# Weight sort moved from ScalarE to VectorE and GpSimd, and input-load completion counted per pair of slots

A Trainium2 kernel in Tile, reviewed for correctness before it was run.

## The reference

~~~python
import numpy as np
import jax
import jax.numpy as jnp
def _softmax(x, axis=-1):
    return jax.nn.softmax(x, axis=axis)
def _gelu(x):
    return jax.nn.gelu(x, approximate=True)
def _silu(x):
    return jax.nn.silu(x)
def _sigmoid(x):
    return jax.nn.sigmoid(x)
def _layernorm(x, axis=-1, eps=1e-05):
    m = jnp.mean(x, axis=axis, keepdims=True)
    v = jnp.var(x, axis=axis, keepdims=True)
    return (x - m) / jnp.sqrt(v + eps)
def _scatter_add(tgt, idx, src, axis=0):
    return tgt.at[idx].add(src)
def _segment_sum(src, seg, n):
    return jax.ops.segment_sum(src, seg, n)
kernel_name = 'mk_cond_resid_d1_seqx_r2_f87d8e'
def setup_inputs(seed: int=0):
    np.random.seed(seed)
    _w = jnp.asarray
    def _rec_inputs():
        import jax
        import jax.numpy as jnp
        _rk = jax.random.key(seed)
        x = -7.109e-05 + 0.9999 * jax.random.normal(jax.random.fold_in(_rk, 1), (128, 128, 1024), jnp.float32)
        _lenS = 128 - jax.random.randint(jax.random.fold_in(_rk, 7), (128,), 0, max(1, 128 // 4) + 1, jnp.int32)
        _lenS2 = 128 - jax.random.randint(jax.random.fold_in(_rk, 8), (128,), 0, max(1, 128 // 4) + 1, jnp.int32)
        itok_B_0_7 = jax.random.randint(jax.random.fold_in(_rk, 11), (128,), 0, 8, jnp.int32)
        return (x, itok_B_0_7)
    x, itok_B_0_7 = _rec_inputs()
    def _L0_cond_setup():
        import jax, jax.numpy as jnp
        import numpy as np
        B, C, D, T, N_SUBJECTS = (128, 128, 128, 1024, 8)
        key = jax.random.key(seed)
        kx, ks, kw = jax.random.split(key, 3)
        x = jax.random.normal(kx, (B, C, T), dtype=jnp.float32)
        subjects = jax.random.randint(ks, (B,), 0, N_SUBJECTS, dtype=jnp.int64)
        weights = jax.random.normal(kw, (N_SUBJECTS, C, D), dtype=jnp.float32) * (1.0 / C ** 0.5)
        return {'x': x, 'subjects': subjects, 'weights': weights}
    _L0_cond_all = _L0_cond_setup()
    _L0_cond_in = {k: v for k, v in _L0_cond_all.items() if k in ('weights',)}
    del _L0_cond_all
    return {'x': x, 'itok_B_0_7': itok_B_0_7, 'L0_cond_weights': _L0_cond_in['weights']}
def reference(x, itok_B_0_7, L0_cond_weights):
    import jax
    import jax.numpy as jnp
    def _L0_cond_ref(x, subjects, weights):
        import jax, jax.numpy as jnp
        import numpy as np
        B, C, D, T, N_SUBJECTS = (128, 128, 128, 1024, 8)
        w = weights[subjects]
        out = jnp.einsum('bct,bcd->bdt', x, w)
        return out
    x = x + _L0_cond_ref(x, itok_B_0_7, L0_cond_weights)
    return x
_drawn_inputs = setup_inputs
def setup_inputs(seed=0):
    import zlib
    import numpy as np
    out = dict(_drawn_inputs(seed))
    spreads = {}
    factors = {}
    for name, (base, spread) in spreads.items():
        noise = np.random.default_rng([zlib.crc32(name.encode()), seed]).standard_normal(out[name].shape)
        drawn = base * np.exp(spread * noise) if base else spread * noise
        out[name] = jnp.asarray(drawn.astype(out[name].dtype))
    for name, factor in factors.items():
        out[name] = (out[name] * factor).astype(out[name].dtype)
    return out
~~~

## The kernel before

This version passed the check below.

~~~python
from contextlib import ExitStack
import concourse.bass as bass
import concourse.tile as tile
from concourse import mybir
from concourse._compat import with_exitstack
F32 = mybir.dt.float32
I32 = mybir.dt.int32
ALU = mybir.AluOpType
H = 2
P = 2
R = 2
N = 512
IN = 8
OUT = 8
BEHIND = 3
EARLY = 8
LAST = 8
PAIR = 2
WHOLE = 12
DMA = 16
IDLE = 5
ROWS = 4
ALIGN = 4096
QUEUES = {mybir.EngineType.SP: "qSPDynamicHW", mybir.EngineType.Activation: "qActDynamicHW"}
def transfer(nc, engine, out, in_):
    later, nc._always_lower_symbolic_ap = nc._always_lower_symbolic_ap, False
    ins, outs = engine.lower_ap_dma(in_), engine.lower_ap_dma(out)
    nc._always_lower_symbolic_ap = later
    return engine.add_instruction(
        mybir.InstDMACopy(
            name=nc.get_next_instruction_name(),
            engine=engine.engine,
            ins=ins,
            outs=outs,
            mode="Copy",
            cce_op=ALU.bypass,
            queue=QUEUES[engine.engine],
        )
    )
@with_exitstack
def kernel_body(
    ctx: ExitStack,
    tc: tile.TileContext,
    x: bass.AP,
    subjects: bass.AP,
    weights: bass.AP,
    out: bass.AP,
):
    nc = tc.nc
    B, C, T = x.shape
    S, _, D = weights.shape
    A = C // R
    Q = P * H
    NT = B // Q
    NP = B // H
    SIZE = R * T
    def sbuf(name, *shape, dtype=F32):
        return ctx.enter_context(nc.sbuf_tensor(name, list(shape), dtype)).ap()
    ws = [sbuf(f"w{p}", C, 1, R * D) for p in range(P)]
    given, near, wrap = (sbuf(name, 1, B, dtype=I32) for name in ("given", "near", "wrap"))
    room = -(nc.sbuf_base + -nc.sbuf_base % 32) % ALIGN
    if room:
        sbuf("room", C, room // 4)
    x_in = sbuf("x_in", C, IN * SIZE)
    x_out = sbuf("x_out", C, OUT * P * SIZE)
    w_all = sbuf("w_all", C, S, R * D)
    w_raw = x_out[:A, (OUT * P - 1) * SIZE :]
    zeros = sbuf("zeros", C, N)
    index = sbuf("index", 1, B + Q, dtype=I32)
    ps = [ctx.enter_context(nc.psum_tensor(f"ps{p}", [C, R, T], F32)).ap() for p in range(P)]
    s_given = tc.alloc_semaphore("s_given")
    s_wall = tc.alloc_semaphore("s_wall")
    s_index = tc.alloc_semaphore("s_index")
    s_zeros = tc.alloc_semaphore("s_zeros")
    s_sort = tc.alloc_semaphore("s_sort")
    s_product = tc.alloc_semaphore("s_product")
    s_added = tc.alloc_semaphore("s_added")
    s_ready = tc.alloc_semaphore("s_ready")
    s_go = tc.alloc_semaphore("s_go")
    s_room = tc.alloc_semaphore("s_room")
    s_in = [tc.alloc_semaphore(f"s_in{k}") for k in range(IN)]
    s_out = [tc.alloc_semaphore(f"s_out{k}") for k in range(OUT)]
    stores = [(i, 1) for i in range(NT - WHOLE)]
    stores += [(i, PAIR) for i in range(NT - WHOLE, NT, PAIR)]
    counts = [0] * OUT
    stored = {}
    for i, n in stores:
        counts[i % OUT] += DMA
        stored[i] = counts[i % OUT]
    def load(j):
        at = j % IN * SIZE
        transfer(
            nc,
            nc.scalar,
            x_in[:, at : at + SIZE],
            x[j * H : (j + 1) * H].rearrange("h (b r) t -> (h b) (r t)", r=ROWS),
        ).then_inc(s_in[j % IN], DMA)
    def store(i, n):
        at = i % OUT * P * SIZE
        return transfer(
            nc,
            nc.sync,
            out[i * Q : (i + n) * Q].rearrange("(p h) (a r) t -> (h a) p (r t)", h=H, r=R),
            x_out[:, at : at + n * P * SIZE].rearrange("d (o f) -> d o f", o=1),
        )
    def subjects_of(i):
        _, subject = nc.values_load_multi_w_load_instructions(
            index[0:1, i] if isinstance(i, slice) else index[0:1, bass.ds(i * Q, Q)],
            engines=[mybir.EngineType.DVE],
            min_val=0,
            max_val=S - 1,
            skip_runtime_bounds_check_because="the index is clamped on the chip above",
        )
        return subject
    def place(p, subject):
        for h in range(H):
            copy = nc.vector.tensor_copy(
                ws[p][h * A : (h + 1) * A],
                w_all[h * A : (h + 1) * A, bass.ds(subject[p * H + h], 1), :],
            )
        copy.then_inc(s_go, 1)
    def multiply(k):
        p = k % P
        nc.tensor.wait_ge(s_go, 1).then_inc(s_go, -1)
        nc.tensor.wait_ge(s_ready, 1).then_inc(s_ready, -1)
        pieces = [(e, t) for e in range(R) for t in range(0, T, N)]
        for b in range(len(pieces)):
            for r in range(R):
                for h in range(H):
                    e, t = pieces[(b + 2 * h) % len(pieces)]
                    rows = slice(h * A, (h + 1) * A)
                    at = k * SIZE + r * T + t
                    mm = nc.tensor.matmul(
                        ps[p][rows, e, t : t + N],
                        ws[p][rows, 0, r * D + e * A : r * D + (e + 1) * A],
                        x_in[rows, at : at + N],
                        start=r == 0,
                        stop=r == R - 1,
                    )
        mm.then_inc(s_product, 1)
    def add(turn, p):
        nc.vector.wait_ge(s_product, 1).then_inc(s_product, -1)
        nc.vector.tensor_tensor(
            x_out[:, bass.ds(turn % OUT * (P * SIZE) + p * SIZE, SIZE)],
            ps[p].rearrange("d r t -> d (r t)"),
            x_in[:, bass.ds(turn % (IN // P) * (P * SIZE) + p * SIZE, SIZE)],
            ALU.add,
        ).then_inc(s_added, 1)
    def sort(engine, h):
        target = w_all[h * A : (h + 1) * A].rearrange("c s (r e a) -> c (s r) e a", r=R, e=R)
        source = w_raw.rearrange("c (g a e) -> c g e a", g=S * R, e=R)
        if engine is nc.scalar:
            engine.copy(target, source).then_inc(s_sort, 1)
        else:
            engine.tensor_copy(target, source).then_inc(s_sort, 1)
    with tc.tile_critical():
        nc.sync.dma_start(
            w_raw.rearrange("a (s f) -> a s f", s=S),
            weights.rearrange("s (a r) d -> a s (r d)", r=R),
        ).then_inc(s_wall, DMA)
        nc.sync.dma_start(given, subjects.rearrange("(o b) -> o b", o=1)).then_inc(s_given, DMA)
        nc.vector.memset(zeros, 0.0).then_inc(s_zeros, 1)
        nc.tensor.wait_ge(s_zeros, 1)
        for _ in range(IDLE):
            nc.tensor.matmul(ps[P - 1][:, R - 1, :N], zeros[:, :D], zeros, start=True, stop=True)
        nc.vector.memset(index[:, B:], 0).then_inc(s_index, 1)
        for j in range(IN):
            load(j)
        nc.scalar.wait_ge(s_wall, DMA)
        sort(nc.scalar, 1)
        for j in range(IN, NP):
            nc.scalar.wait_ge(s_added, j - IN + 1)
            load(j)
        nc.vector.wait_ge(s_wall, DMA)
        sort(nc.vector, 0)
        nc.vector.wait_ge(s_given, DMA)
        nc.vector.tensor_scalar(near, given, -S, S - 1, ALU.max, ALU.min).then_inc(s_index, 1)
        nc.vector.wait_ge(s_index, 2)
        nc.vector.tensor_scalar(wrap, near, 0, S, ALU.is_lt, ALU.mult).then_inc(s_index, 1)
        nc.vector.wait_ge(s_index, 3)
        nc.vector.tensor_tensor(index[:, :B], near, wrap, ALU.add).then_inc(s_index, 1)
        nc.gpsimd.wait_ge(s_zeros, 1).then_inc(s_room, OUT)
        for i in range(NT):
            if i - OUT in stored:
                n = 1 if i - OUT < NT - WHOLE else PAIR
                nc.gpsimd.wait_ge(s_out[i % OUT], stored[i - OUT]).then_inc(s_room, n)
            for j in range(i * P, (i + 1) * P):
                nc.gpsimd.wait_ge(s_in[j % IN], DMA * (j // IN + 1)).then_inc(s_ready, 1)
        for i, n in stores[:-1]:
            nc.sync.wait_ge(s_added, (i + n + (BEHIND if EARLY <= i < NT - LAST else 0)) * P)
            store(i, n).then_inc(s_out[i % OUT], DMA)
        nc.sync.wait_ge(s_added, NP)
        nc.vector.wait_ge(s_index, 4)
        nc.vector.wait_ge(s_sort, 2)
        subject = subjects_of(slice(0, Q))
        for p in range(P):
            place(p, subject)
        with nc.vector.Fori(0, NT) as turn:
            subject = subjects_of(turn + 1)
            nc.vector.wait_ge(s_room, 1).then_inc(s_room, -1)
            for p in range(P):
                add(turn, p)
                place(p, subject)
        with nc.tensor.Fori(0, NP // IN):
            for k in range(IN):
                multiply(k)
    with tc.tile_critical() as waits:
        for i, n in stores[:-1]:
            if i >= NT - OUT:
                nc.scalar.wait_ge(s_out[i % OUT], stored[i])
    last = store(*stores[-1])
    tc.add_manual_dep(
        last.ins,
        waits.name,
        mybir.DependencyInfo(mybir.DependencyClass.NoSync, mybir.DependencyReason.SCHED_ONLY),
        reason="the end of the program waits for it",
    )
_INS = ["x", "itok_B_0_7", "L0_cond_weights"]
_OUTS = [((128, 128, 1024), "float32")]
def kernel(**inputs):
    import numpy as _np
    import concourse.bacc as _bacc
    import concourse.tile as _tile
    from concourse import mybir as _mybir
    from concourse.bass_utils import run_bass_kernel_spmd as _run
    nc = _bacc.Bacc("TRN2", target_bir_lowering=False, num_devices=1)
    arrays, args = {}, []
    for name in _INS:
        a = _np.ascontiguousarray(inputs[name])
        arrays[f"in_{name}_dram"] = a
        args.append(nc.dram_tensor(f"in_{name}_dram", a.shape, _mybir.dt.from_np(a.dtype), kind="ExternalInput").ap())
    for i, (shape, dtype) in enumerate(_OUTS):
        dt = _mybir.dt.from_np(_np.dtype(dtype))
        args.append(nc.dram_tensor(f"out_{i}_dram", shape, dt, kind="ExternalOutput").ap())
    with _tile.TileContext(nc) as tc:
        kernel_body(tc, *args)
    r = _run(nc, [arrays], core_ids=[0])
    return r.results[0]["out_0_dram"]
~~~

## The change

The change frees the ScalarE queue of the one-time weight sort, so that it only issues input loads. VectorE now sorts the lower half and a quarter of the upper half, while GpSimd sorts the remaining `SHARE` subjects of the upper half. Input loads are counted on one semaphore per pair of slots, so GpSimd needs one wait per turn to release two products. The first load has its own semaphore `s_head`, so the first product can start without waiting for the second load.

~~~diff
--- before.py
+++ after.py
@@ -18,8 +18,9 @@
 PAIR = 2
 WHOLE = 12
 DMA = 16
 IDLE = 5
+SHARE = 6
 ROWS = 4
 ALIGN = 4096
 QUEUES = {mybir.EngineType.SP: "qSPDynamicHW", mybir.EngineType.Activation: "qActDynamicHW"}
 def transfer(nc, engine, out, in_):
@@ -77,9 +78,10 @@
     s_added = tc.alloc_semaphore("s_added")
     s_ready = tc.alloc_semaphore("s_ready")
     s_go = tc.alloc_semaphore("s_go")
     s_room = tc.alloc_semaphore("s_room")
-    s_in = [tc.alloc_semaphore(f"s_in{k}") for k in range(IN)]
+    s_head = tc.alloc_semaphore("s_head")
+    s_in = [tc.alloc_semaphore(f"s_in{k}") for k in range(IN // P)]
     s_out = [tc.alloc_semaphore(f"s_out{k}") for k in range(OUT)]
     stores = [(i, 1) for i in range(NT - WHOLE)]
     stores += [(i, PAIR) for i in range(NT - WHOLE, NT, PAIR)]
     counts = [0] * OUT
@@ -93,9 +95,9 @@
             nc,
             nc.scalar,
             x_in[:, at : at + SIZE],
             x[j * H : (j + 1) * H].rearrange("h (b r) t -> (h b) (r t)", r=ROWS),
-        ).then_inc(s_in[j % IN], DMA)
+        ).then_inc(s_in[j // P % (IN // P)] if j else s_head, DMA)
     def store(i, n):
         at = i % OUT * P * SIZE
         return transfer(
             nc,
@@ -145,15 +147,15 @@
             ps[p].rearrange("d r t -> d (r t)"),
             x_in[:, bass.ds(turn % (IN // P) * (P * SIZE) + p * SIZE, SIZE)],
             ALU.add,
         ).then_inc(s_added, 1)
-    def sort(engine, h):
-        target = w_all[h * A : (h + 1) * A].rearrange("c s (r e a) -> c (s r) e a", r=R, e=R)
-        source = w_raw.rearrange("c (g a e) -> c g e a", g=S * R, e=R)
-        if engine is nc.scalar:
-            engine.copy(target, source).then_inc(s_sort, 1)
-        else:
-            engine.tensor_copy(target, source).then_inc(s_sort, 1)
+    def sort(engine, h, first, last):
+        engine.tensor_copy(
+            w_all[h * A : (h + 1) * A, first:last].rearrange("c s (r e a) -> c (s r) e a", r=R, e=R),
+            w_raw[:, first * R * D : last * R * D].rearrange(
+                "c (g a e) -> c g e a", a=D // R, e=R
+            ),
+        ).then_inc(s_sort, 1)
     with tc.tile_critical():
         nc.sync.dma_start(
             w_raw.rearrange("a (s f) -> a s f", s=S),
             weights.rearrange("s (a r) d -> a s (r d)", r=R),
@@ -163,17 +165,17 @@
         nc.tensor.wait_ge(s_zeros, 1)
         for _ in range(IDLE):
             nc.tensor.matmul(ps[P - 1][:, R - 1, :N], zeros[:, :D], zeros, start=True, stop=True)
         nc.vector.memset(index[:, B:], 0).then_inc(s_index, 1)
-        for j in range(IN):
-            load(j)
-        nc.scalar.wait_ge(s_wall, DMA)
-        sort(nc.scalar, 1)
-        for j in range(IN, NP):
-            nc.scalar.wait_ge(s_added, j - IN + 1)
+        for j in range(NP):
+            if j >= IN:
+                nc.scalar.wait_ge(s_added, j - IN + 1)
             load(j)
         nc.vector.wait_ge(s_wall, DMA)
-        sort(nc.vector, 0)
+        sort(nc.vector, 0, 0, S)
+        sort(nc.vector, 1, SHARE, S)
+        nc.gpsimd.wait_ge(s_wall, DMA)
+        sort(nc.gpsimd, 1, 0, SHARE)
         nc.vector.wait_ge(s_given, DMA)
         nc.vector.tensor_scalar(near, given, -S, S - 1, ALU.max, ALU.min).then_inc(s_index, 1)
         nc.vector.wait_ge(s_index, 2)
         nc.vector.tensor_scalar(wrap, near, 0, S, ALU.is_lt, ALU.mult).then_inc(s_index, 1)
@@ -183,16 +185,20 @@
         for i in range(NT):
             if i - OUT in stored:
                 n = 1 if i - OUT < NT - WHOLE else PAIR
                 nc.gpsimd.wait_ge(s_out[i % OUT], stored[i - OUT]).then_inc(s_room, n)
-            for j in range(i * P, (i + 1) * P):
-                nc.gpsimd.wait_ge(s_in[j % IN], DMA * (j // IN + 1)).then_inc(s_ready, 1)
+            if i == 0:
+                nc.gpsimd.wait_ge(s_head, DMA).then_inc(s_ready, 1)
+                nc.gpsimd.wait_ge(s_in[0], DMA * (P - 1)).then_inc(s_ready, P - 1)
+            else:
+                k, turns = i % (IN // P), i // (IN // P) + 1
+                nc.gpsimd.wait_ge(s_in[k], DMA * (P * turns - (k == 0))).then_inc(s_ready, P)
         for i, n in stores[:-1]:
             nc.sync.wait_ge(s_added, (i + n + (BEHIND if EARLY <= i < NT - LAST else 0)) * P)
             store(i, n).then_inc(s_out[i % OUT], DMA)
         nc.sync.wait_ge(s_added, NP)
         nc.vector.wait_ge(s_index, 4)
-        nc.vector.wait_ge(s_sort, 2)
+        nc.vector.wait_ge(s_sort, 3)
         subject = subjects_of(slice(0, Q))
         for p in range(P):
             place(p, subject)
         with nc.vector.Fori(0, NT) as turn:
~~~

## The check

The check is the build for the chip, then a run in the instruction-level simulator with its race detector on. The run must end, and the outputs must be finite and agree with the reference within bounds. The ways it can end:

A. it passes
B. a data race: two accesses to the same memory (SBUF, PSUM or DRAM) that nothing orders, a PSUM bank conflict among them
C. a semaphore race: a wait that different increments can meet, or an increment or clear that is not ordered with a wait and can change what the wait sees
D. deadlock or hang: instructions wait on each other for ever, whether the build finds the cycle, the simulator stops, or the run times out
E. NaN or inf turns up in an output or on the way
F. wrong values: finite, but they differ from the reference by more than the check allows
G. a read of memory that was never written or still holds another tile's data, or an access out of bounds
H. the build refuses the kernel: no space, an operand or instruction that the hardware rules do not allow, or a check of the builder such as low-precision accumulation
I. the chip stops the program with an error

## The review, before the run

**Sort shapes.** For n subjects both views are `[64, 2n, 2, 64]`. The source has g = n·256/128 = 2n with `a=D//R` = 64, and the target has (s r) = 2n. The column mapping d = 2a+e → e·64+a is unchanged. The pieces cover lower 0:8, upper 6:8 and upper 0:6, with no gap or overlap.

**Sort ordering.** `w_raw` is read only after `wait_ge(s_wall, DMA)` on both engines. `s_sort` receives 2 + 1 increments and VectorE waits for 3, so all three are needed. `w_raw` aliases slot 7, p=1 of `x_out`. VectorE first overwrites it at turn 7, after `wait_ge(s_sort, 3)`, so that is safe.

**Legality.** The upper-half copies read partitions 0–63 and write 64–127, in SBUF only. ScalarE did the same shift before. The GpSimd form is new, but the starts are quadrant aligned and nothing touches PSUM.

**Progress.** GpSimd now waits for `s_wall` before it grants `s_room` and `s_ready`. That load depends on no other engine, so no cycle arises. `s_ready` gets 1 + 1 + 31·2 = 64 increments for 64 products.

**Slot reuse in `x_in`.** Load j waits for `s_added >= j - IN + 1`, so the add that last read the slot has finished. This is unchanged. `x_out`, `s_out`, the PSUM tiles and the index arithmetic are also unchanged.

**Load semaphores, turns 1 and later.** `s_in[1]` gets loads 2 and 3, and turn 1 waits for 32, so both must land in full. Loads 10 and 11 are issued after adds 2 and 3, which follow that wait. At turn 4 the wait on `s_in[0]` is 16·(2·2−1) = 48, from loads 1, 8 and 9. Loads 16 and 17 follow adds 8 and 9, and so follow that wait. These counts are exact.

**Load semaphores, turn 0.** This is the place that deserves the least trust. Load 0 goes to `s_head`; load 1 goes to `s_in[0]`. GpSimd runs `wait_ge(s_head, DMA).then_inc(s_ready, 1)`, then `wait_ge(s_in[0], DMA * (P - 1))`, which is 16.

Load 8 also increments `s_in[0]`, because 8 // 2 % 4 = 0. ScalarE issues it after `s_added >= 1`. The chain behind that is add 0, product 0, the first `s_ready` increment, then `s_head`. The other inputs to that chain (`s_go`, `s_sort`, the initial `s_room` grant) lie before the wait on `s_in[0]`. Nothing in it requires that GpSimd has passed the wait for 16, or that load 1 has landed.

So loads 1 and 8 may be in flight together on one semaphore while a wait for 16 is open. Fifteen engine completions of load 1 plus one of load 8 would meet it. Product 1 would then read slot 1 of `x_in` before all of it has landed.

Both loads share the ScalarE queue, but the Trainium skill's page "DMA: Bandwidth & Descriptors" says that completion is not FIFO per issuing engine. It also warns about exactly this wait when two DMAs in flight share a semaphore. The old code was safe: the next load on load 1's semaphore was load 9, and it followed add 1, hence the wait for load 1.

In simulated time load 1 almost surely lands first, since loads 2–7 are queued ahead of load 8 and product 0 must also finish. Values should therefore be right. The question is whether the race detector credits an order that only timing supplies. It might do so if it treats one queue as in-order, or if it merges GpSimd's second `s_ready` increment into the first PE wait.

**Numerics.** The fp32 copies and the matmul order are unchanged.

Chances: A 0.34, B 0.05, C 0.54, D 0.01, E 0.00, F 0.02, G 0.01, H 0.03, I 0.00.

Forecast: C

## The result

The version failed with a semaphore race.

~~~text
SemaphoreRace: Activation (I-76) increments semaphore 111:s_in0 from 16 to 32 and is not ordered after Pool (I-200)'s wait for it >= 16, which can be met by Activation (I-68) (incremented it to 16) and also by this update: on hardware the wait may pass after either.
~~~

## The repair

A later version passed the same check. Against the failing version:

~~~diff
--- before.py
+++ after.py
@@ -167,8 +167,8 @@
             nc.tensor.matmul(ps[P - 1][:, R - 1, :N], zeros[:, :D], zeros, start=True, stop=True)
         nc.vector.memset(index[:, B:], 0).then_inc(s_index, 1)
         for j in range(NP):
-            if j >= IN:
-                nc.scalar.wait_ge(s_added, j - IN + 1)
+            if j >= IN and j % P == 0:
+                nc.scalar.wait_ge(s_added, j - IN + P)
             load(j)
         nc.vector.wait_ge(s_wall, DMA)
         sort(nc.vector, 0, 0, S)
~~~

## Why

The fault lies in two lines of the change and one wait that was left as it was. The loads now signal with `.then_inc(s_in[j // P % (IN // P)] if j else s_head, DMA)`. With P = 2 and IN = 8 the index is j // 2 % 4, so load 1 and load 8 both increment `s_in[0]`; load 0 goes to `s_head`. Turn 0 on GpSimd waits in two steps, and the second is `nc.gpsimd.wait_ge(s_in[0], DMA * (P - 1)).then_inc(s_ready, P - 1)`, a wait for 16. ScalarE issues load 8 after `nc.scalar.wait_ge(s_added, j - IN + 1)`, which for j = 8 is `s_added >= 1`.

Follow what that guard proves. `s_added` reaches 1 with add 0, which needs product 0, which needs one `s_ready`. That one comes from the wait on `s_head`, so of turn 0's two load waits only that one is proved passed, and of the input loads only load 0 is proved landed. Neither the landing of load 1 nor the passing of the wait for 16 is in the chain. Load 8 may raise `s_in[0]` while that wait is still open.

The message fits. Pool I-200 is the wait for 16, and turn 0 has the only such wait on `s_in[0]`. I-68 takes the count to 16, so it is load 1. I-76 takes it from 16 to 32, so it is load 8. In the simulated run load 1's increment came first; the tool objects that nothing orders load 8's increment after the wait.

Later turns do not have the gap, because one wait there releases both products of the turn. Turn 1 waits for 32 on `s_in[1]`, and load 10 needs add 2, whose `s_ready` comes from that wait. At turn 4 the wait on `s_in[0]` is 48, and load 16 needs add 8, released by that same wait. Only turn 0 splits its release over two semaphores.

The repair makes ScalarE wait only before even loads, with `if j >= IN and j % P == 0:`, and for one add more: `nc.scalar.wait_ge(s_added, j - IN + P)`. Load 8 now needs `s_added >= 2`, hence add 1 and product 1. Product 0 has consumed the first `s_ready`, so product 1 needs the second, which GpSimd gives only after passing the wait for 16. Load 8 is therefore ordered after that wait, and load 1 has landed in full. This is a cure, since it adds the missing order on the machine itself.

The dropped waits before odd loads lose nothing. Load 9 needs add 1, that is `s_added >= 2`, and the wait before load 8, earlier in the same queue, already gives it. The same holds for every pair.

Had the waits before the odd loads been kept, the stricter wait would have been needed only at j = 8. With those waits dropped, the stricter wait of each later pair also guards the odd load's slot, at the price of delaying the even load by one add. Undoing the sharing, for instance with a separate semaphore for load 1 and the later counts on `s_in[0]` lowered to match, should also cure it (not run).

The split sort, `SHARE`, and the `s_sort` count of 3 have no part in the fault: the passing version leaves them untouched. The evidence does not settle what the stricter wait costs in time, or whether any value would have been wrong in the failing run.

## On a chip

It could do harm: the Trainium skill's page "DMA: Bandwidth & Descriptors" says that engine completions of two DMAs in flight on one semaphore can fill a count before the first has fully landed, so product 1 could read part of slot 1 of `x_in` too early. The page reports stale data from this pattern on trn2. For this kernel no chip run is shown, and by the code load 1 would have to lag until add 0 is done and load 8 has begun to complete, so the harm would probably be rare.

## The review in hindsight

The forecast was right, and the message names the two loads and the wait that the review named. The step that decided it was to write out what load 8's guard proves, add 0, product 0, the first `s_ready`, `s_head`, and then to say: "Nothing in it requires that GpSimd has passed the wait for 16, or that load 1 has landed." The comparison with the old code, where the next load on load 1's semaphore was load 9, which followed add 1, pointed to the order that the repair restores.

The 0.34 for a pass rested on the thoughts that the detector might treat "one queue as in-order" or might merge GpSimd's second `s_ready` increment into the first PE wait. The message reports two increments by the same Activation queue and still finds load 8's not ordered after the wait, so neither thought held. The skill page the review cites already says that completion is not FIFO per issuing engine, so more weight on C was justified.

## What to carry to other kernels

When several DMAs are moved onto a shared semaphore, list every wait on it and, for each, the next DMA that increments it; then write out the chain that lets that DMA issue and check that it passes through the wait. Look hardest at the first or last trip when it is split off to start early: here releasing product 0 from its own semaphore left add 0 proving only half of what a reused slot pair needed. Between two DMAs' increments of one semaphore, issue order on one queue and likely timing do not count as order; look in the chain for the wait itself, or for the landing of the loads it counts.
